# A change to a kernel

A Trainium2 kernel in raw Bass. Each change is traced through the code before it is run; then its result is given, and at the end why.

## The inputs

The reference program's inputs, by name, type and shape:

~~~text
x: float32 [2, 2048, 512]
cond_1024: float32 [2, 512]
L0_cond_Wx: float32 [512, 512]
L0_cond_Wh: float32 [512, 512]
L0_cond_b: float32 [512]
L0_ffn_w1: float32 [2048, 512]
L0_ffn_b1: float32 [2048]
L0_ffn_w2: float32 [512, 2048]
L0_ffn_b2: float32 [512]
~~~

## The kernel

This version passes the check below. Parts that the changes do not touch are left out, as marked.

~~~python
from contextlib import ExitStack
import concourse.bass as bass
from concourse import mybir
ALU = mybir.AluOpType
ACT = mybir.ActivationFunctionType
F32 = mybir.dt.float32
BF16 = mybir.dt.bfloat16
F16 = mybir.dt.float16
U16 = mybir.dt.uint16
I16 = mybir.dt.int16
I32 = mybir.dt.int32
AX_X = mybir.AxisListType.X
AX_XY = mybir.AxisListType.XY
P = 128
BATCH, T, D, F = 2, 2048, 512, 2048
KT = D // P
FT = F // P
COLS = P
CHUNKS = COLS // BATCH
STEPS = T // CHUNKS
# ... lines 21 to 26 left out
WH_SCALE = 256.0
SEAM_TOL = 2.0 ** -17
GTOK = 512
NTOK = BATCH * T
GROUPS = NTOK // GTOK
SLOTS_PER_GROUP = GTOK // COLS
FIRST_GROUP = (STEPS - GUESS) // SLOTS_PER_GROUP
assert FIRST_GROUP * SLOTS_PER_GROUP == STEPS - GUESS == FIXED
X_ORDER = tuple((i + FIRST_GROUP) % GROUPS for i in range(GROUPS))
HALF = GTOK // 2
SUM_BANK, CROSS_BANK = 2, 3
GUESS_FROM = 15
def chain_bank(i):
    return (i + 1) % 2
def guess_of(n):
    step = STEPS - GUESS + (n - GUESS_FROM) // 2
    return step if n >= GUESS_FROM and (n - GUESS_FROM) % 2 == 0 and step < STEPS else None
# ... lines 44 to 50 stand in the diff
    return (g + FIRST_GROUP) % GROUPS
STORED_AT = {5: 0, 6: 3, 7: 0, 3: 3, 0: 0, 1: 1, 2: 2}
# ... lines 53 to 55 left out
QUARTERS = 4
PAIRS = FT // 2
LAST_TURN = GROUPS - 1
UNCHECKED = 2
ACC_RING = 4
LATE = HELD[0]
SCALED_PAIRS = (GROUPS - 1) * PAIRS + LATE // 2
EPS = 1e-8
ROUND = 1.5 * 2.0 ** 23
ACT_MAX = 255.0
# ... lines 66 to 75 stand in the diff
IDLE_BANK = 7
SPARE_BANK, HIDDEN_BANK = 4, 5
STAT_LINKS = 6
def rnn_ffn_program(nc, xT, h0T, wx, wh, bT, w1, b1T, w2, b2T, ident, yT):
    with ExitStack() as ctx:
        def sb(name, shape, dt):
            return ctx.enter_context(nc.sbuf_tensor(name, shape, dt))
# ... lines 83 to 89 stand in the diff
            return area if dtype == F32 else area.bitcast(dtype)
        xw_words = STEPS * KT * COLS
        xw_area = part(0, xw_words)
# ... lines 93 to 98 left out
        x_in = states_flat[:, D:D + KT * NTOK].rearrange("p (g k t) -> p g k t", g=GROUPS, k=KT)
# ... lines 100 to 112 left out
        seam_diff = part(after_fixed + 3584, 512).rearrange("p (k c) -> p k c", k=KT)
        keep_words = FT * GTOK
        keep_at = xw_words + D - keep_words
        assert keep_at + KEPT * keep_words == work + keep_words
# ... lines 117 to 138 stand in the diff
        w2_ints = x_done.bitcast(F16).rearrange("p g k t -> p (g k t)").rearrange(
            "p (i f) -> p i f", i=KT)
        def last_at(f):
            return f if f < HELD[0] else f - len(HELD)
        def last_pair(f):
            return last_keep[:, last_at(f):last_at(f) + 2, :]
        spill = nc.dram_tensor("spill", (SPILL, P, keep_words), F32, kind="Internal").ap()
# ... lines 146 to 168 left out
        s_hid_inv = sb("s_hid_inv", [P, 1], F32)
# ... lines 170 to 176 left out
        scale1 = sb("scale1", [P, FT], F32)
        bias1 = sb("bias1", [P, FT], F32)
        s2 = sb("s2", [P, KT], F32)
        s2_inv = sb("s2_inv", [P, KT], F32)
        s2_bits = sb("s2_bits", [P, KT], F32)
        bq2 = sb("bq2", [P, KT], F32)
        t2 = sb("t2", [P, KT], F32)
        bank = ctx.enter_context(nc.psum_tensor("bank", [P, 8, 512], F32))
        wx_in = [sem(f"wx_in{k}") for k in range(KT)]
        x0_in = [sem(f"x0_in{k}") for k in range(KT)]
# ... lines 187 to 190 left out
        x_landed = [sem(f"x_landed{i}") for i in range(2)]
# ... lines 192 to 199 left out
        w2_turned = sem("w2_turned")
# ... lines 201 to 204 left out
        product = {n: sem(f"product{n}") for n in range(1, 8)}
# ... lines 206 to 240 left out
        acc_ready = sem("acc_ready")
        half_ready = sem("half_ready")
        acc_seen = sem("acc_seen")
        acc_kept = sem("acc_kept")
        spare_kept = sem("spare_kept")
        kept_seen = sem("kept_seen")
        spilled = [sem(f"spilled{n}") for n in range(QUARTERS)]
        fetched = [sem(f"fetched{n}") for n in range(QUARTERS)]
        hid_ready = sem("hid_ready")
        hid_turned = sem("hid_turned")
        hid_row = sem("hid_row")
        hid_spread = sem("hid_spread")
# ... lines 253 to 272 stand in the diff
            return engine.value_load(redo_flag[:, :], min_val=0, max_val=P)
# ... lines 274 to 279 left out
                then()
# ... lines 281 to 287 stand in the diff
            if i < GROUPS - 2:
                free = xw_area[:, X_ORDER[GROUPS - 2 + i % 2] * KT * GTOK:][:, 0:KT * GTOK]
# ... lines 290 to 293 left out
        def xw_part(i, r, t):
            first = X_ORDER[i] * SLOTS_PER_GROUP + t * (SLOTS_PER_GROUP // 2)
            return xw[:, first:first + SLOTS_PER_GROUP // 2, 2 * r:2 * r + 2, :]
        block = ctx.enter_context(nc.Block())
        @block.sync
        def _(sp):
# ... lines 300 to 303 left out
            nc.sync.dma_start(id32[:, :], ident).then_inc(small_in, 16)
# ... lines 305 to 311 stand in the diff
            def w1_piece(i, par):
                return w_in[:, par, :].rearrange("p (a d) -> p a d", a=4), w1_v[i]
            load_x(1, 1, first=True)
# ... lines 315 to 328 left out
            sp.wait_ge(product[3], GROUPS - 1)
            sp.wait_ge(w_in_free, 2 + KT)
# ... lines 331 to 333 left out
            sp.wait_ge(w1_turned, 16 * FT)
            sp.wait_ge(w_in_free, 2 + 2 * KT)
# ... lines 336 to 381 stand in the diff
            nc.gpsimd.dma_start(b1_sb[:, :], b1T).then_inc(b12_in, 16)
# ... lines 383 to 385 left out
            def x_sums(i):
                pool.wait_ge(x_landed[i % 2], i * 8 + 8 * (i % 2))
                if i == GROUPS - 2:
                    pool.wait_ge(xw_acc, KT)
                elif i > 2:
                    pool.wait_ge(product[4], i - 2)
                if i == GROUPS - 1:
                    pool.wait_ge(product[3], 1)
                done = 4 * (i - 1)
                nc.gpsimd.tensor_tensor(x_sum(i, 1), x_part(i, 0, 1), x_part(i, 0, 0),
                                        ALU.subtract).then_inc(x_sums_ready, 1)
                pool.wait_ge(x_sums_ready, done + 1)
                nc.gpsimd.tensor_tensor(x_sum(i, 3), x_part(i, 1, 1), x_part(i, 0, 1),
                                        ALU.subtract).then_inc(x_sums_ready, 1)
                nc.gpsimd.tensor_tensor(x_sum(i, 2), x_part(i, 1, 1), x_sum(i, 1),
                                        ALU.subtract).then_inc(x_sums_ready, 1)
                pool.wait_ge(x_sums_ready, done + 3)
                nc.gpsimd.tensor_tensor(x_sum(i, 4), x_part(i, 1, 0), x_sum(i, 2),
# ... lines 404 to 422 stand in the diff
            pe.wait_ge(idle_set, 1)
            idle_products(IDLE_START, 7, idle_in[:, 0:P], idle_in)
            def half_product(n, at, weights, x_half, first=False):
                for k in range(2):
                    for j in range(2):
                        mm = nc.tensor.matmul(bank[:, at, j * HALF:(j + 1) * HALF],
                                              weights[:, k, j * P:(j + 1) * P], x_half[:, k, :],
                                              start=(first and j == 0 and k == 0), stop=(k == 1),
                                              skip_group_check=True)
# ... lines 432 to 587 left out
            for t in range(1, FIXED + 1):
# ... lines 589 to 595 stand in the diff
            keep_going(IDLE_STATES[2])
            count_seams(0, 3)
            def first_pair(states_in, pair, made, by_k=False, last=False):
                tiles = [(f, k) for f in (2 * pair, 2 * pair + 1) for k in range(KT)]
                if by_k:
                    tiles.sort(key=lambda t: t[1])
                for f, k in tiles:
                    if by_k and f == 0:
                        pe.wait_ge(q_ready, k + 1)
                    mm = nc.tensor.matmul(bank[:, f % 8, :], w1t[:, k, f * P:(f + 1) * P],
                                          states_in[:, k, :], start=(k == 0), stop=(k == KT - 1))
                    if last and f == FT - 2 and k == KT - 1:
                        mm.then_inc(half_ready, 1)
                mm.then_inc(made, 1)
# ... lines 610 to 642 left out
            pe.wait_ge(acc_kept, all_kept - 1)
            pe.wait_ge(hid_ready, 1)
            nc.tensor.transpose(bank[0:1, HIDDEN_BANK, 0:P], s_hid[:, :], id32[:, :]).then_inc(
# ... lines 646 to 648 left out
            nc.tensor.matmul(bank[:, HIDDEN_BANK, P:P + 1], ones[:, :], stat_row[:, 0:1], start=True,
                             stop=True).then_inc(hid_spread, 1)
# ... lines 651 to 701 stand in the diff
                first = X_ORDER[0] * SLOTS_PER_GROUP
                nc.scalar.activation(xw[:, first:first + SLOTS_PER_GROUP, j, :],
                                     bank[:, j, :].rearrange("p (s c) -> p s c", c=COLS),
                                     ACT.Identity, bias=b_sb[:, j:j + 1]).then_inc(xw_kept, 1)
            def keep_half(i, r, t, kept):
                out = xw_part(i, r, t)
                for j in range(2):
                    nc.scalar.activation(
                        out[:, :, j, :], bank[:, chain_bank(i), j * HALF:(j + 1) * HALF].rearrange(
                            "p (s c) -> p s c", c=COLS),
                        ACT.Identity, bias=b_sb[:, 2 * r + j:2 * r + j + 1]).then_inc(kept, 1)
            def keep_p1(i, n):
                guess_around(n)
                act.wait_ge(product[1], i)
# ... lines 716 to 853 left out
            def keep_pair(out, f, first_kept=None):
                for e in range(2):
                    kept = nc.scalar.activation(out[:, e, :], bank[:, (f + e) % 8, :], ACT.Identity,
                                                bias=bq1[:, f + e:f + e + 1],
                                                scale=s1_bits[:, f + e:f + e + 1])
# ... lines 859 to 862 left out
            for turn, g in enumerate(TURNS[:-1]):
# ... lines 864 to 869 left out
                for pair in range(PAIRS):
                    act.wait_ge(acc_ready, turn * PAIRS + pair + 1)
                    if turn >= 2:
                        act.wait_ge(kept_seen, (turn - 2) * PAIRS + pair + 1)
                    if staged and pair % (PAIRS // QUARTERS) == 0:
                        act.wait_ge(spilled[pair * QUARTERS // PAIRS], (staged[-1] + 1) * 16)
                    f = 2 * pair
                    keep_pair(keep[:, at, f:f + 2, :], f)
            for pair in range(PAIRS):
                f = 2 * pair
                if f not in HELD:
                    act.wait_ge(acc_ready, (GROUPS - 1) * PAIRS + pair + 1)
                    if f > HELD[-1]:
                        act.wait_ge(acc_seen, pair - HELD[0] // 2 + 1)
# ... lines 884 to 922 stand in the diff
                ins.then_inc(link, 1)
                dve.wait_ge(link, value)
            nc.vector.memset(idle_in, 0.0).then_inc(idle_set, 1)
            dve.sem_inc(w_in_free, 2)
            W_LINKS = 6
            def begin_integers(g, scales, inverses, absmax, first, n):
                par = g % 2
                dve.wait_ge(w_landed[par], g * 8 + (16 - 8 * par))
                src = w_in[:, par, :].rearrange("p (a d) -> p a d", a=n)
# ... lines 932 to 938 left out
                for a in range(n):
                    last = nc.vector.tensor_scalar(src[:, a, :], src[:, a, :],
# ... lines 941 to 1197 left out
            for turn, g in enumerate(TURNS):
                if turn + AHEAD < GROUPS:
                    quantise(turn + AHEAD)
                for pair in range(LATE // 2 if g == LAST else PAIRS):
                    f = 2 * pair
                    dve.wait_ge(acc_kept, ACC_RING + turn * PAIRS + pair + 1)
                    source = last_pair(f) if g == LAST else keep[:, STORED_AT[g], f:f + 2, :]
# ... lines 1205 to 1207 left out
            for f, width in ((LATE, 2), (LATE + 2, 2), (LATE + 4, 2), (LATE + 6, 1), (LATE + 7, 1)):
# ... lines 1209 to 1212 left out
                last = nc.vector.tensor_reduce(late_max[:, f - LATE:f - LATE + width],
                                               bank[:, f % 8:f % 8 + width, :], AX_X, ALU.max)
                if f != FT - 2:
                    last.then_inc(acc_seen, 1)
            dve.wait_ge(kept_seen, SCALED_PAIRS)
            dve.wait_ge(acc_seen, PAIRS - HELD[0] // 2)
# ... lines 1219 to 1224 left out
            nc.vector.tensor_reduce(stat_row[:, 0:1], bank[0:1, HIDDEN_BANK, 0:P], AX_X,
                                    ALU.max).then_inc(hid_row, 1)
            dve.wait_ge(hid_spread, 1)
# ... lines 1228 to 1276 stand in the diff
            bias_steps(b2_sb, s2_inv, t2)
            quantised_bias(bq2, b2_sb, s2, t2)
# ... lines 1279 to 1305 stand in the diff
        "b_t": by_partition(inputs["L0_cond_b"], KT),
        "w1": np.ascontiguousarray(inputs["L0_ffn_w1"]),
        "b1_t": by_partition(inputs["L0_ffn_b1"], FT),
        "w2": np.ascontiguousarray(inputs["L0_ffn_w2"]),
        "b2_t": by_partition(inputs["L0_ffn_b2"], KT),
        "identity": np.eye(P, dtype=np.float32),
    }
# ... lines 1313 to 1320 stand in the diff
~~~

## The check

Each version is built for the chip and then run in the instruction-level simulator with its race detector on. The run must end, and the outputs must be finite and agree with the reference within bounds. A version can fail by a data race, a semaphore race, a deadlock, NaN or inf, wrong values, a read of memory that it has not written, or a refusal by the build. The simulator fills memory that was never written with NaN and refuses most reads of bytes that still belong to an earlier tile.

## Change 1, to the kernel above

~~~diff
--- before.py
+++ after.py
@@ -44,7 +44,6 @@
 KEPT, SPILL = 4, 3
 LAST = 4
 HELD = (8, 9, 10, 11)
-PLACE = {0: 0, 1: 1, 2: 2, 3: 3, 5: 0, 6: 1, 7: 2}
 SPILLED = (5, 6, 7)
 TURNS = (5, 6, 7, 3, 0, 1, 2, LAST)
 def tokens(g):
@@ -66,10 +65,25 @@
 W_MIN, W_MAX = -128.0, 127.0
 LOWEST = -1.0e30
 BITS_UNIT = 2.0 ** -24
-HQ_RING = 8
-OWN = (0, 4, 8, 12)
-Y_RING = KT
+ORDER = (LAST, 0, 1, 2, 3, 5, 6, 7)
+SECOND = range(1, GROUPS)
+HALF_F = FT // 2
+BLOCKS = ((0, 0), (0, 1), (1, 0), (1, 1))
+B00, B01, B10, B11 = range(4)
+FIRST_ACT, FIRST_DVE = (1, 3, 5, 7), (0, 2, 4, 6)
+PAIRS_ACT, PAIRS_DVE = (0, 2, 4, 6, 7), (1, 3, 5)
 TOGETHER = 3
+SUM_OF = {1: 1, 3: 2, 2: 3, 4: 4}
+def made_by_act(n, p):
+    mine = FIRST_ACT if n == 0 else PAIRS_ACT
+    before = 0 if n == 0 else len(FIRST_ACT) + (n - 1) * len(PAIRS_ACT)
+    return before + sum(o <= p for o in mine)
+def made_by_dve(n, p):
+    mine = FIRST_DVE if n == 0 else PAIRS_DVE
+    before = 0 if n == 0 else len(FIRST_DVE) + (n - 1) * len(PAIRS_DVE)
+    return before + sum(o <= p for o in mine)
+def sums_made(n, m):
+    return 4 * (n - 1) + SUM_OF[m]
 IDLE_START = 7
 IDLE_STATES = (5, 2, 1)
 IDLE_HIDDEN = (4, 1, 3)
@@ -83,7 +97,7 @@
         def sem(name):
             return ctx.enter_context(nc.semaphore(name))
         arena_words = (STEPS * KT * COLS + (1 + STEPS) * D + FT * GTOK
-                       + HQ_RING * GTOK // 2 + GTOK)
+                       + KT * GTOK + GTOK)
         arena = sb("arena", [P, arena_words], F32)
         def part(at, words, dtype=F32):
             area = arena[:, at:at + words]
@@ -117,22 +131,52 @@
         keep_flat = part(keep_at, KEPT * keep_words)
         keep = keep_flat.rearrange("p (g f t) -> p g f t", g=KEPT, f=FT)
         rings = work + keep_words
-        hidden = part(rings, HQ_RING * GTOK // 2, U16).rearrange("p (r t) -> p r t", r=HQ_RING)
-        hq = part(rings, HQ_RING * GTOK // 2, F16).rearrange("p (r t) -> p r t", r=HQ_RING)
+        xb_words = KT * GTOK
+        xb = part(rings, xb_words).rearrange("p (r t j u) -> p r t j u", r=2, t=2, j=2)
         q_first_ints = part(rings, KT * GTOK // 2, U16).rearrange("p (k t) -> p k t", k=KT)
         q_first = part(rings, KT * GTOK // 2, F16).rearrange("p (k t) -> p k t", k=KT)
-        u_own = part(rings + HQ_RING * GTOK // 2, GTOK, I16).rearrange(
-            "p (r t) -> p r t", r=2)
+        u_own = part(rings + xb_words, GTOK, I16).rearrange("p (r t) -> p r t", r=2)
         last_tiles = FT - len(HELD)
         last_keep = part(0, last_tiles * GTOK).rearrange("p (f t) -> p f t", f=last_tiles)
-        xb = part(last_tiles * GTOK, KT * GTOK).rearrange("p (k t) -> p k t", k=KT)
-        y_scaled = part((last_tiles + KT) * GTOK, GTOK)
-        assert (last_tiles + KT + 1) * GTOK <= keep_at
+        assert keep_words + GTOK == keep_at
+        def slot_at(n):
+            g = ORDER[n]
+            return 0 if g in (LAST, SPILLED[0]) else keep_at + (g if g < KEPT else g - SPILLED[1]) * keep_words
+        def hidden_at(n, f):
+            if n == 0:
+                return last_tiles * GTOK + f * GTOK // 2 if f < HALF_F else (f - HALF_F) * GTOK // 2
+            return slot_at(n) + f * GTOK // 2
+        def hidden_ints(n, p):
+            return part(hidden_at(n, 2 * p), GTOK, U16).rearrange("p (e t) -> p e t", e=2)
+        def hidden_tile(f):
+            return part(hidden_at(0, f), GTOK // 2, F16)
+        def hidden_part(n, c, t):
+            half = part(hidden_at(n, c * HALF_F), HALF_F * GTOK // 2, F16)
+            return half.rearrange("p (f t u) -> p f t u", f=HALF_F, t=2)[:, :, t, :]
+        def hidden_sum(n, m):
+            at = slot_at(n) + keep_words // 2 + (m - 1) * HALF_F * HALF // 2
+            return part(at, HALF_F * HALF // 2, F16).rearrange("p (f u) -> p f u", f=HALF_F)
+        def kept_pair(n, p):
+            return part(slot_at(n) + 2 * p * GTOK, 2 * GTOK).rearrange("p (e t) -> p e t", e=2)
         assert Q_SLOT[LAST] * KT * GTOK // 2 >= last_tiles * GTOK
         w1_words = sb("w1_words", [P, KT * F // 2], F32)
         w1t = w1_words[:, :].bitcast(F16).rearrange("p (k f) -> p k f", k=KT)
         wx_sums = w1_words[:, 0:4 * 2 * HALF].rearrange("p (i k n) -> p i k n", i=4, k=2)
         w2t = sb("w2t", [P, FT, D], F16)
+        w2_words = HALF_F * HALF // 2
+        def w2_part(c, r):
+            return w2t[:, c * HALF_F:(c + 1) * HALF_F, r * HALF:(r + 1) * HALF]
+        def w2_sum(m):
+            if m == 3:
+                return w2_part(0, 1)
+            area = w1_words[:, m * w2_words:(m + 1) * w2_words].bitcast(F16)
+            return area.rearrange("p (f n) -> p f n", f=HALF_F)
+        piece_areas = (w1_words[:, 3 * w2_words:3 * w2_words + GTOK],
+                       w1_words[:, 3 * w2_words + GTOK:3 * w2_words + 2 * GTOK],
+                       part(keep_words, GTOK), part(rings + xb_words, GTOK))
+        assert 3 * w2_words + 2 * GTOK == KT * F // 2
+        def piece(b):
+            return piece_areas[b].rearrange("p (j u) -> p j u", j=2)
         w1_ints = w2t
         x_done = x_in[:, X_ORDER[2]:X_ORDER[2] + 2]
         assert X_ORDER[3] == X_ORDER[2] + 1
@@ -253,20 +297,26 @@
         sums_scale_ready = sem("sums_scale_ready")
         scales1_ready = sem("scales1_ready")
         scales2_ready = sem("scales2_ready")
-        relu_ready = sem("relu_ready")
+        hid_act = sem("hid_act")
+        hid_dve = sem("hid_dve")
         own_rounded = sem("own_rounded")
-        own_ready = sem("own_ready")
-        hq_used = sem("hq_used")
-        y_acc = sem("y_acc")
-        y_half = sem("y_half")
-        y_ready = sem("y_ready")
-        xb_landed = [sem(f"xb_landed{k}") for k in range(KT)]
-        xb_begun = sem("xb_begun")
-        xb_ready = sem("xb_ready")
-        y_stored = [sem(f"y_stored{k}") for k in range(KT)]
-        xT_v = xT.rearrange("(k p) (g t) -> g p k t", p=P, t=GTOK)
-        yT_v = yT.rearrange("(k p) (g t) -> g k p t", p=P, t=GTOK)
-        xTk_v = xT.rearrange("(k p) (g t) -> g k p t", p=P, t=GTOK)
+        hid_sums = sem("hid_sums")
+        w2_sums = sem("w2_sums")
+        w2_last_sum = sem("w2_last_sum")
+        plain_ready = sem("plain_ready")
+        second = {m: sem(f"second{m}") for m in range(1, 8)}
+        piece_kept = [sem(f"piece_kept{b}") for b in range(KT)]
+        piece_added = [sem(f"piece_added{b}") for b in range(KT)]
+        out_ready = {b: sem(f"out_ready{b}") for b in (B00, B01, B11)}
+        xb_landed = [sem(f"xb_landed{b}") for b in range(KT)]
+        y_stored = [sem(f"y_stored{b}") for b in range(KT)]
+        x_v = xT.rearrange("g p (b u) -> g p b u", b=KT)
+        y_v = yT.rearrange("g p (b u) -> g b p u", b=KT)
+        def x_block(g, b):
+            if tokens(g) != X_ORDER[0]:
+                return x_v[tokens(g)][:, b, :].rearrange("p (j u) -> p j u", j=2)
+            r, t = BLOCKS[b]
+            return x_v[tokens(g)].rearrange("p (r j) (t u) -> r t p j u", r=2, t=2)[r, t]
         w1_v = w1.rearrange("(i a p) d -> i p a d", a=4, p=P)
         w2_v = w2.rearrange("(i p) f -> i p f", p=P)
         def load_flag(engine):
@@ -281,7 +331,7 @@
         def wx_part(c, r):
             return wx_sb[:, 2 * c:2 * c + 2, r * HALF:(r + 1) * HALF]
         def x_part(i, c, t):
-            return x_in[:, X_ORDER[i], 2 * c:2 * c + 2, t * HALF:(t + 1) * HALF]
+            return x_in[:, X_ORDER[i], 2 * c + t, :].rearrange("p (k u) -> p k u", k=2)
         def x_sum(i, n):
             if n == 3:
                 return x_part(i, 0, 1)
@@ -305,7 +355,7 @@
             def load_x(i, par, first=False):
                 if not first:
                     sp.wait_ge(x_landed[par], (i - 2) * 8 if par == 0 else (i - 1) * 8)
-                nc.sync.dma_start(x_in[:, X_ORDER[i]], xT_v[X_ORDER[i]]).then_inc(x_landed[par], 16)
+                nc.sync.dma_start(x_in[:, X_ORDER[i]], x_v[X_ORDER[i]]).then_inc(x_landed[par], 16)
             def load_w(g, par, piece):
                 sp.wait_ge(w_in_free, g + 1)
                 nc.sync.dma_start(*piece).then_inc(w_landed[par], 16)
@@ -336,46 +386,74 @@
             for i in range(KT):
                 nc.sync.dma_start_transpose(w2t[:, :, i * P:(i + 1) * P],
                                             w2_ints[:, i, :]).then_inc(w2_turned, 16)
-            piece = keep_words // QUARTERS
+            quarter = keep_words // QUARTERS
             per = PAIRS // QUARTERS
             for s, g in enumerate(SPILLED):
                 for n in range(QUARTERS):
                     sp.wait_ge(acc_kept, ACC_RING + s * PAIRS + (n + 1) * per)
                     if s > 0:
                         sp.wait_ge(spilled[n], 16 * s)
-                    at = STORED_AT[g] * keep_words + n * piece
-                    nc.sync.dma_start(spill[s, :, n * piece:(n + 1) * piece],
-                                      keep_flat[:, at:at + piece]).then_inc(spilled[n], 16)
+                    at = STORED_AT[g] * keep_words + n * quarter
+                    nc.sync.dma_start(spill[s, :, n * quarter:(n + 1) * quarter],
+                                      keep_flat[:, at:at + quarter]).then_inc(spilled[n], 16)
             def fetch(s, quarters):
-                sp.wait_ge(relu_ready, (s + 1) * (PAIRS - len(OWN)))
-                sp.wait_ge(own_ready, (s + 1) * len(OWN))
                 for n in quarters:
                     sp.wait_ge(spilled[n], 16 * SPILL)
                     if s > 0:
                         sp.wait_ge(fetched[n], 16 * s)
-                    at = PLACE[SPILLED[s]] * keep_words + n * piece
-                    nc.sync.dma_start(keep_flat[:, at:at + piece],
-                                      spill[s, :, n * piece:(n + 1) * piece]).then_inc(fetched[n], 16)
-            def store(g):
-                for d in range(KT):
-                    sp.wait_ge(y_ready, Y_RING + g * KT + d + 1)
-                    nc.sync.dma_start(yT_v[tokens(g), d], xb[:, d]).then_inc(y_stored[d], 16)
-            def load_again(g):
-                for d in range(KT):
-                    sp.wait_ge(y_stored[d], g * 16)
-                    nc.sync.dma_start(xb[:, d], xTk_v[tokens(g), d]).then_inc(xb_landed[d], 16)
-            sp.wait_ge(acc_ready, GROUPS * PAIRS)
-            for d in range(KT):
-                nc.sync.dma_start(xb[:, d], xTk_v[tokens(0), d]).then_inc(xb_landed[d], 16)
-            for g in range(2 * SPILL):
-                store(g)
-                load_again(g + 1)
-                fetch(g // 2, (0, 1) if g % 2 == 0 else (2, 3))
-            store(GROUPS - 2)
-            load_again(GROUPS - 1)
-            store(GROUPS - 1)
-            for d in range(KT):
-                sp.wait_ge(y_stored[d], 16 * GROUPS)
+                    nc.sync.dma_start(part(slot_at(KEPT + 1 + s) + n * quarter, quarter),
+                                      spill[s, :, n * quarter:(n + 1) * quarter]).then_inc(fetched[n], 16)
+            def store(n, b):
+                nc.sync.dma_start(y_v[tokens(ORDER[n]), b],
+                                  xb[:, b // 2, b % 2]).then_inc(y_stored[b], 16)
+            def load_again(n, b):
+                if n < GROUPS:
+                    if n > 0:
+                        sp.wait_ge(y_stored[b], 16 * n)
+                    nc.sync.dma_start(xb[:, b // 2, b % 2],
+                                      x_block(ORDER[n], b)).then_inc(xb_landed[b], 16)
+            for b in range(KT):
+                load_again(0, b)
+            sp.wait_ge(hid_act, made_by_act(0, PAIRS))
+            sp.wait_ge(hid_dve, made_by_dve(0, PAIRS))
+            fetch(0, (1, 2))
+            sp.wait_ge(plain_ready, KT)
+            fetch(0, (0, 3))
+            for b in range(KT):
+                sp.wait_ge(piece_added[2 * (b // 2)], 1)
+                sp.wait_ge(piece_added[2 * (b // 2) + 1], 1)
+                store(0, b)
+                if b % 2 == 1:
+                    load_again(1, b - 1)
+                    load_again(1, b)
+            sp.wait_ge(out_ready[B00], 1)
+            store(1, B00)
+            load_again(2, B00)
+            for n in SECOND:
+                if n > 1:
+                    sp.wait_ge(out_ready[B01], n - 1)
+                    store(n - 1, B01)
+                    load_again(n, B01)
+                s = (n - 2) // 2 + 1
+                if s in range(1, SPILL):
+                    sp.wait_ge(second[3], s)
+                    fetch(s, (2 * (n % 2),))
+                sp.wait_ge(out_ready[B11], n)
+                store(n, B11)
+                load_again(n + 1, B11)
+                sp.wait_ge(piece_added[B10], n + 1)
+                store(n, B10)
+                load_again(n + 1, B10)
+                if n < GROUPS - 2:
+                    sp.wait_ge(out_ready[B00], n + 1)
+                    store(n + 1, B00)
+                    load_again(n + 2, B00)
+                if s in range(1, SPILL):
+                    fetch(s, (2 * (n % 2) + 1,))
+            sp.wait_ge(out_ready[B01], GROUPS - 1)
+            store(GROUPS - 1, B01)
+            for b in range(KT):
+                sp.wait_ge(y_stored[b], 16 * GROUPS)
         @block.gpsimd
         def _(pool):
             nc.gpsimd.dma_start(states[:, 0, :, 0:BATCH], h0T).then_inc(h0_in, 16)
@@ -404,19 +482,36 @@
                                         ALU.subtract).then_inc(x_sums_ready, 1)
             for i in range(1, GROUPS):
                 x_sums(i)
-            pool.wait_ge(scales2_ready, 1)
-            with pool.Fori(0, GROUPS) as g:
-                for d in range(KT):
-                    pool.wait_ge(xb_landed[d], g * 16 + 16)
-                    pool.sem_inc(xb_begun, 1)
-                    nc.gpsimd.tensor_scalar(xb[:, d], xb[:, d], bq2[:, d:d + 1], None,
-                                            ALU.add).then_inc(xb_ready, 1)
+            pool.wait_ge(w2_turned, 16 * KT)
+            pool.wait_ge(acc_ready, GROUPS * PAIRS)
+            nc.gpsimd.tensor_tensor(w2_sum(0), w2_part(0, 1), w2_part(1, 1),
+                                    ALU.add).then_inc(w2_sums, 1)
+            pool.wait_ge(w2_sums, 1)
+            nc.gpsimd.tensor_tensor(w2_sum(1), w2_sum(0), w2_part(0, 0),
+                                    ALU.subtract).then_inc(w2_sums, 1)
+            nc.gpsimd.tensor_tensor(w2_sum(2), w2_part(0, 0), w2_part(0, 1),
+                                    ALU.subtract).then_inc(w2_sums, 1)
+            for d in range(KT):
+                tile = xb[:, d // 2, :, d % 2, :]
+                pool.wait_ge(xb_landed[2 * (d // 2)], 16)
+                pool.wait_ge(xb_landed[2 * (d // 2) + 1], 16)
+                pool.wait_ge(piece_kept[d], 1)
+                nc.gpsimd.tensor_tensor(tile, tile, piece(d), ALU.add).then_inc(piece_added[d], 1)
+            def add_piece(n, b):
+                block = xb[:, b // 2, b % 2]
+                pool.wait_ge(xb_landed[b], 16 * (n + 1))
+                pool.wait_ge(piece_kept[b], n + 1)
+                nc.gpsimd.tensor_tensor(block, block, piece(b), ALU.add).then_inc(piece_added[b], 1)
+            add_piece(1, B00)
+            for n in SECOND:
+                add_piece(n, B11)
+                if n < GROUPS - 1:
+                    add_piece(n + 1, B00)
+                add_piece(n, B01)
+                add_piece(n, B10)
         @block.tensor
         def _(pe):
             pe.sem_inc(acc_kept, ACC_RING)
-            pe.sem_inc(hq_used, HQ_RING)
-            pe.sem_inc(y_ready, Y_RING)
-            pe.sem_inc(y_half, 1)
             def idle_products(n, at, weights, source):
                 for _ in range(n):
                     nc.tensor.matmul(bank[:, at, :], weights, source, start=True, stop=True)
@@ -589,7 +684,7 @@
                 fix_step(t)
             pe.wait_ge(w2_turned, 16 * KT)
             def keep_going(n, at=IDLE_BANK):
-                idle_products(n, at, w1t[:, 0, 0:P], w1t[:, 0, 0:GTOK])
+                idle_products(n, at, w2t[:, 0, 0:P], w2t[:, 0, 0:GTOK])
             pe.wait_ge(fixed_ready, 2 * (FIXED - 1))
             keep_going(IDLE_STATES[0])
             spread_stat(0, lambda: keep_going(IDLE_STATES[1]))
@@ -651,51 +746,94 @@
             keep_going(IDLE_HIDDEN[2], SPARE_BANK)
             pe.wait_ge(acc_kept, all_kept)
             pe.wait_ge(scales1_ready, 1)
-            def second_product(g, f, d):
+            def plain_product(f, d):
                 return nc.tensor.matmul(bank[:, 4 + d, :], w2t[:, f, d * P:(d + 1) * P],
-                                        hq[:, f % HQ_RING, :], start=(f == 0), stop=(f == FT - 1))
-            def wait_hidden(g, f):
-                first = f - f % 2
-                mine = sum(o < first for o in OWN)
-                if first in OWN:
-                    pe.wait_ge(own_ready, g * len(OWN) + mine + 1)
+                                        hidden_tile(f), start=(f == 0), stop=(f == FT - 1))
+            def wait_hidden(n, p):
+                pe.wait_ge(hid_act, made_by_act(n, p))
+                pe.wait_ge(hid_dve, made_by_dve(n, p))
+            for f in range(FT - TOGETHER):
+                if f // 2 in FIRST_DVE:
+                    pe.wait_ge(hid_dve, made_by_dve(0, f // 2))
                 else:
-                    pe.wait_ge(relu_ready, g * (PAIRS - len(OWN)) + first // 2 - mine + 1)
-            def opening_products(g):
-                for f in range(2):
-                    wait_hidden(g, f)
-                    for d in range(KT - 1):
-                        if f == 0:
-                            pe.wait_ge(y_ready, g * KT + d + 1)
-                        second_product(g, f, d)
-                pe.wait_ge(y_half, g + 1)
-                for f in range(2):
-                    second_product(g, f, KT - 1).then_inc(hq_used, 1)
-            def last_products(g):
+                    pe.wait_ge(hid_act, made_by_act(0, f // 2))
                 for d in range(KT):
-                    for f in range(FT - TOGETHER, FT):
-                        if d == 0:
-                            wait_hidden(g, f)
-                        mm = second_product(g, f, d)
-                        if d == KT - 1:
-                            mm.then_inc(hq_used, 1)
-                    if d < KT - 1:
-                        mm.then_inc(y_acc, 1)
-            def second_products(g):
-                opening_products(g)
-                for f in range(2, FT - TOGETHER):
-                    wait_hidden(g, f)
-                    for d in range(KT):
-                        mm = second_product(g, f, d)
-                    mm.then_inc(hq_used, 1)
-                last_products(g)
-            with pe.Fori(0, GROUPS) as g:
-                second_products(g)
+                    plain_product(f, d)
+            wait_hidden(0, PAIRS - 1)
+            for d in range(KT):
+                for f in range(FT - TOGETHER, FT):
+                    mm = plain_product(f, d)
+                mm.then_inc(plain_ready, 1)
+            def quarter_product(m, at, weights, values, first=False):
+                for k in range(HALF_F):
+                    for j in range(2):
+                        mm = nc.tensor.matmul(bank[:, at, j * HALF:(j + 1) * HALF],
+                                              weights[:, k, j * P:(j + 1) * P], values[:, k, :],
+                                              start=(first and j == 0 and k == 0),
+                                              stop=(k == HALF_F - 1), skip_group_check=True)
+                mm.then_inc(second[m], 1)
+            def second1(n):
+                wait_hidden(n, HALF_F // 2 - 1)
+                if n > 2:
+                    pe.wait_ge(piece_kept[B10], n - 1)
+                quarter_product(1, chain_bank(n), w2_part(0, 0), hidden_part(n, 0, 0), first=True)
+            def second2(n):
+                wait_hidden(n, PAIRS - 1)
+                if n > 1:
+                    pe.wait_ge(out_ready[B00], n - 1)
+                quarter_product(2, SUM_BANK, w2_part(1, 0), hidden_part(n, 1, 0), first=True)
+            def second6(n):
+                pe.wait_ge(w2_sums, 2)
+                pe.wait_ge(hid_sums, sums_made(n, 2))
+                pe.wait_ge(piece_kept[B00], n + 1)
+                quarter_product(6, chain_bank(n), w2_sum(1), hidden_sum(n, 2))
+            def second7(n):
+                pe.wait_ge(w2_sums, 3)
+                pe.wait_ge(hid_sums, sums_made(n, 3))
+                pe.wait_ge(piece_kept[B01], n + 1)
+                quarter_product(7, chain_bank(n), w2_sum(2), hidden_sum(n, 3))
+            def second5(n):
+                pe.wait_ge(hid_sums, sums_made(n, 1))
+                if n > 1:
+                    pe.wait_ge(out_ready[B01], n - 1)
+                quarter_product(5, CROSS_BANK, w2_sum(0), hidden_sum(n, 1), first=True)
+            def second4(n):
+                pe.wait_ge(hid_sums, sums_made(n, 4))
+                pe.wait_ge(piece_kept[B11], n + 1)
+                quarter_product(4, chain_bank(n), w2_part(1, 1), hidden_sum(n, 4))
+            def second3(n):
+                pe.wait_ge(w2_last_sum, 1)
+                pe.wait_ge(out_ready[B11], n)
+                quarter_product(3, CROSS_BANK, w2_sum(3), hidden_part(n, 1, 1))
+            second1(1)
+            second2(1)
+            for n in range(1, GROUPS - 2):
+                second6(n)
+                second1(n + 1)
+                second7(n)
+                second5(n)
+                second4(n)
+                second2(n + 1)
+                second3(n)
+            n = GROUPS - 2
+            second6(n)
+            second1(n + 1)
+            second7(n)
+            second5(n)
+            second4(n)
+            second3(n)
+            n = GROUPS - 1
+            second6(n)
+            second5(n)
+            second7(n)
+            second2(n)
+            second4(n)
+            second3(n)
         @block.scalar
         def _(act):
-            x0_v = xTk_v[X_ORDER[0]]
             for k in range(KT):
-                nc.scalar.dma_start(x_in[:, X_ORDER[0], k, :], x0_v[k]).then_inc(x0_in[k], 16)
+                nc.scalar.dma_start(x_in[:, X_ORDER[0], k, :],
+                                    x_v[X_ORDER[0]][:, k, :]).then_inc(x0_in[k], 16)
             act.wait_ge(small_in, 32)
             def keep_direct(j):
                 act.wait_ge(xw_acc, j + 1)
@@ -884,39 +1022,73 @@
                     keep_pair(last_keep[:, last_at(f):last_at(f) + 2, :], f,
                               first_kept=spare_kept if f % 8 == SPARE_BANK and f > HELD[-1] else None)
             act.wait_ge(scales1_ready, 1)
-            def relus(g, source, fetches=None, first=False):
-                for f in range(0, FT, 2):
-                    if f == 4 and not first:
-                        scale_output(g - 1)
-                    if f in OWN:
-                        continue
-                    if fetches is not None:
-                        act.wait_ge(fetched[f * QUARTERS // FT], fetches * 16)
-                    act.wait_ge(hq_used, g * FT + f + 2)
-                    if source is None and f in HELD:
-                        for e in range(2):
-                            made = nc.scalar.activation(
-                                hidden[:, (f + e) % HQ_RING, :], bank[:, (f + e) % 8, :], ACT.Relu,
-                                bias=bias1[:, f + e:f + e + 1], scale=scale1[:, f + e:f + e + 1])
-                    else:
-                        src = last_pair(f) if source is None else source(f)
-                        made = nc.scalar.activation(hidden[:, f % HQ_RING:f % HQ_RING + 2, :], src,
-                                                    ACT.Relu, scale=s_hid_inv[:, 0:1])
-                    made.then_inc(relu_ready, 1)
-            def scale_output(g):
-                d = KT - 1
-                act.wait_ge(hq_used, HQ_RING + g * FT + FT)
-                act.wait_ge(y_ready, Y_RING + g * KT)
-                nc.scalar.mul(y_scaled[:, :], bank[:, 4 + d, :],
-                              s2_bits[:, d:d + 1]).then_inc(y_half, 1)
-            relus(0, lambda f: keep[:, 0, f:f + 2, :], first=True)
+            def first_hidden(p):
+                f = 2 * p
+                if p >= HALF_F // 2:
+                    act.wait_ge(hid_dve, made_by_dve(0, 0))
+                if f in HELD:
+                    for e in range(2):
+                        made = nc.scalar.activation(
+                            hidden_ints(0, p)[:, e, :], bank[:, (f + e) % 8, :], ACT.Relu,
+                            bias=bias1[:, f + e:f + e + 1], scale=scale1[:, f + e:f + e + 1])
+                else:
+                    made = nc.scalar.activation(hidden_ints(0, p), last_pair(f), ACT.Relu,
+                                                scale=s_hid_inv[:, 0:1])
+                made.then_inc(hid_act, 1)
+            def hidden_pair(n, p):
+                if n not in SECOND:
+                    return
+                if n > KEPT:
+                    act.wait_ge(fetched[p // 2], 16 * (n - KEPT))
+                if p // 2 in PAIRS_DVE:
+                    act.wait_ge(hid_dve, made_by_dve(n, p // 2))
+                nc.scalar.activation(hidden_ints(n, p), kept_pair(n, p), ACT.Relu,
+                                     scale=s_hid_inv[:, 0:1]).then_inc(hid_act, 1)
+            def keep_plain(d):
+                act.wait_ge(plain_ready, d + 1)
+                nc.scalar.activation(piece_areas[d], bank[:, 4 + d, :], ACT.Identity,
+                                     bias=bq2[:, d:d + 1],
+                                     scale=s2_bits[:, d:d + 1]).then_inc(piece_kept[d], 1)
+            def keep_piece(n, b, product):
+                r = b // 2
+                act.wait_ge(second[product], n)
+                act.wait_ge(piece_added[b], n)
+                for j in range(2):
+                    d = 2 * r + j
+                    kept = nc.scalar.activation(
+                        piece(b)[:, j, :], bank[:, chain_bank(n), j * HALF:(j + 1) * HALF],
+                        ACT.Identity, bias=bq2[:, d:d + 1], scale=s2_bits[:, d:d + 1])
+                kept.then_inc(piece_kept[b], 1)
+            first_hidden(1)
+            first_hidden(3)
             act.wait_ge(scales2_ready, 1)
-            with act.Fori(1, LAST) as g:
-                relus(g, lambda f: keep[:, g, f:f + 2, :])
-            relus(LAST, None)
-            with act.Fori(SPILLED[0], GROUPS) as g:
-                relus(g, lambda f: keep[:, g - SPILLED[0], f:f + 2, :],
-                      fetches=g - (SPILLED[0] - 1))
+            first_hidden(5)
+            first_hidden(7)
+            for p in PAIRS_ACT:
+                hidden_pair(1, p)
+            hidden_pair(2, 0)
+            for d in range(KT):
+                keep_plain(d)
+            keep_piece(1, B00, 1)
+            hidden_pair(2, 2)
+            hidden_pair(2, 4)
+            for n in range(1, GROUPS - 1):
+                keep_piece(n, B01, 6)
+                if n == 1:
+                    hidden_pair(2, 6)
+                    hidden_pair(2, 7)
+                keep_piece(n + 1, B00, 1)
+                keep_piece(n, B11, 7)
+                hidden_pair(n + 2, 0)
+                hidden_pair(n + 2, 2)
+                keep_piece(n, B10, 4)
+                hidden_pair(n + 2, 4)
+                hidden_pair(n + 2, 6)
+                hidden_pair(n + 2, 7)
+            n = GROUPS - 1
+            keep_piece(n, B01, 6)
+            keep_piece(n, B11, 7)
+            keep_piece(n, B10, 4)
         @block.vector
         def _(dve):
             def linked(ins, link, value):
@@ -1228,49 +1400,55 @@
             chain(nc.vector.tensor_scalar(s_hid[:, :], bank[:, HIDDEN_BANK, P:P + 1], EPS,
                                           1.0 / ACT_MAX, ALU.max, ALU.mult))
             linked(nc.vector.reciprocal(s_hid_inv[:, :], s_hid[:, :]), scales1_ready, 1)
-            def output(g, tiles, last=False):
-                for d in tiles:
-                    dve.wait_ge(xb_ready, g * KT + d + 1)
-                    if d == KT - 1 and not last:
-                        dve.wait_ge(y_half, 1 + g + 1)
-                        nc.vector.tensor_tensor(xb[:, d], y_scaled[:, :], xb[:, d],
-                                                ALU.add).then_inc(y_ready, 1)
-                        continue
-                    if d < KT - 1:
-                        dve.wait_ge(y_acc, g * (KT - 1) + d + 1)
-                    else:
-                        dve.wait_ge(hq_used, HQ_RING + g * FT + FT)
-                    nc.vector.scalar_tensor_tensor(
-                        out=xb[:, d], in0=bank[:, 4 + d, :], scalar=s2_bits[:, d:d + 1],
-                        in1=xb[:, d], op0=ALU.mult, op1=ALU.add).then_inc(y_ready, 1)
-            def hidden_pair(g, f, source):
-                dve.wait_ge(hq_used, g * FT + f + 2)
-                nc.vector.tensor_scalar(hidden[:, f % HQ_RING:f % HQ_RING + 2, :], source,
-                                        s_hid_inv[:, :], 0.0, ALU.mult,
-                                        ALU.max).then_inc(own_ready, 1)
-            def held_pair(g, f):
-                for e in range(2):
-                    nc.vector.tensor_scalar(u_own[:, e, :], bank[:, (f + e) % 8, :],
-                                            scale1[:, f + e:f + e + 1], bias1[:, f + e:f + e + 1],
-                                            ALU.mult, ALU.add).then_inc(own_rounded, 1)
-                dve.wait_ge(own_rounded, 2)
-                dve.wait_ge(hq_used, g * FT + f + 2)
-                nc.vector.tensor_scalar(hidden[:, f % HQ_RING:f % HQ_RING + 2, :], u_own[:, :, :], 0.0,
-                                        ACT_MAX, ALU.max, ALU.min).then_inc(own_ready, 1)
-            def hidden_group(g, source, fetches=None):
-                for f in OWN:
-                    if f == 4:
-                        output(g - 1, range(KT - 1))
-                    if f == 8:
-                        output(g - 1, range(KT - 1, KT))
-                    if fetches is not None:
-                        dve.wait_ge(fetched[f * QUARTERS // FT], fetches * 16)
-                    if source is None and f in HELD:
-                        held_pair(g, f)
-                    else:
-                        hidden_pair(g, f, last_pair(f) if source is None else source(f))
-            for f in OWN[:2]:
-                hidden_pair(0, f, keep[:, 0, f:f + 2, :])
+            def first_hidden(p):
+                f = 2 * p
+                if f in HELD:
+                    for e in range(2):
+                        nc.vector.tensor_scalar(u_own[:, e, :], bank[:, (f + e) % 8, :],
+                                                scale1[:, f + e:f + e + 1], bias1[:, f + e:f + e + 1],
+                                                ALU.mult, ALU.add).then_inc(own_rounded, 1)
+                    dve.wait_ge(own_rounded, 2)
+                if p >= HALF_F // 2:
+                    dve.wait_ge(hid_act, made_by_act(0, 1))
+                if f in HELD:
+                    made = nc.vector.tensor_scalar(hidden_ints(0, p), u_own[:, :, :], 0.0, ACT_MAX,
+                                                   ALU.max, ALU.min)
+                else:
+                    made = nc.vector.tensor_scalar(hidden_ints(0, p), last_pair(f), s_hid_inv[:, :],
+                                                   0.0, ALU.mult, ALU.max)
+                made.then_inc(hid_dve, 1)
+            def hidden_pair(n, p):
+                if n not in SECOND:
+                    return
+                if n > KEPT:
+                    dve.wait_ge(fetched[p // 2], 16 * (n - KEPT))
+                if p // 2 in PAIRS_ACT:
+                    dve.wait_ge(hid_act, made_by_act(n, p // 2))
+                nc.vector.tensor_scalar(hidden_ints(n, p), kept_pair(n, p), s_hid_inv[:, :], 0.0,
+                                        ALU.mult, ALU.max).then_inc(hid_dve, 1)
+            def hidden_sums(n):
+                dve.wait_ge(hid_act, made_by_act(n, PAIRS - 1))
+                dve.wait_ge(hid_dve, made_by_dve(n, PAIRS - 1))
+                def difference(m, a, b):
+                    nc.vector.tensor_tensor(hidden_sum(n, m), a, b, ALU.subtract).then_inc(hid_sums, 1)
+                difference(1, hidden_part(n, 0, 1), hidden_part(n, 0, 0))
+                difference(3, hidden_part(n, 1, 1), hidden_part(n, 0, 1))
+                dve.wait_ge(hid_sums, sums_made(n, 1))
+                difference(2, hidden_part(n, 1, 1), hidden_sum(n, 1))
+                dve.wait_ge(hid_sums, sums_made(n, 2))
+                difference(4, hidden_part(n, 1, 0), hidden_sum(n, 2))
+            def add_out(n, b, at, product):
+                dve.wait_ge(second[product], n)
+                dve.wait_ge(piece_added[b], n + 1)
+                for j in range(2):
+                    d = 2 * (b // 2) + j
+                    block = xb[:, b // 2, b % 2, j, :]
+                    added = nc.vector.scalar_tensor_tensor(
+                        out=block, in0=bank[:, at, j * HALF:(j + 1) * HALF],
+                        scalar=s2_bits[:, d:d + 1], in1=block, op0=ALU.mult, op1=ALU.add)
+                added.then_inc(out_ready[b], 1)
+            first_hidden(0)
+            first_hidden(2)
             chain(nc.vector.tensor_scalar(s2[:, :], w2_scale[:, :], s_hid[:, :], None, ALU.mult))
             chain(nc.vector.reciprocal(s2_inv[:, :], s2[:, :]))
             chain(nc.vector.tensor_scalar(s2_bits[:, :], s2[:, :], 1.0 / BITS_UNIT, None, ALU.mult))
@@ -1279,27 +1457,50 @@
             chain(nc.vector.tensor_scalar(scale1[:, :], s1_bits[:, :], s_hid_inv[:, :], None, ALU.mult))
             chain(nc.vector.tensor_scalar(bias1[:, :], bq1[:, :], s_hid_inv[:, :], None, ALU.mult))
             dve.sem_inc(scales2_ready, 1)
-            for f in OWN[2:]:
-                hidden_pair(0, f, keep[:, 0, f:f + 2, :])
-            with dve.Fori(1, LAST) as g:
-                hidden_group(g, lambda f: keep[:, g, f:f + 2, :])
-            hidden_group(LAST, None)
-            with dve.Fori(SPILLED[0], GROUPS) as g:
-                hidden_group(g, lambda f: keep[:, g - SPILLED[0], f:f + 2, :],
-                             fetches=g - (SPILLED[0] - 1))
-            output(GROUPS - 1, range(KT), last=True)
+            first_hidden(4)
+            first_hidden(6)
+            for p in PAIRS_DVE:
+                hidden_pair(1, p)
+            hidden_sums(1)
+            dve.wait_ge(plain_ready, KT)
+            dve.wait_ge(w2_sums, 3)
+            nc.vector.tensor_tensor(w2_sum(3), w2_part(1, 0), w2_sum(1),
+                                    ALU.subtract).then_inc(w2_last_sum, 1)
+            for p in PAIRS_DVE:
+                hidden_pair(2, p)
+            add_out(1, B00, SUM_BANK, 2)
+            for n in range(1, GROUPS - 1):
+                if n > 1:
+                    add_out(n - 1, B01, CROSS_BANK, 3)
+                hidden_sums(n + 1)
+                add_out(n, B11, CROSS_BANK, 5)
+                hidden_pair(n + 2, 1)
+                hidden_pair(n + 2, 3)
+                if n < GROUPS - 2:
+                    add_out(n + 1, B00, SUM_BANK, 2)
+                hidden_pair(n + 2, 5)
+            n = GROUPS - 1
+            add_out(n - 1, B01, CROSS_BANK, 3)
+            add_out(n, B11, CROSS_BANK, 5)
+            add_out(n, B00, SUM_BANK, 2)
+            add_out(n, B01, CROSS_BANK, 3)
 def kernel(**inputs):
     import numpy as np
     import concourse.bacc as bacc
     from concourse.bass_utils import run_bass_kernel_spmd
-    def steps_first(a):
-        a = np.asarray(a).reshape(BATCH, CHUNKS, STEPS, D)
-        return np.ascontiguousarray(a.transpose(3, 2, 1, 0).reshape(D, NTOK))
+    def by_blocks(a):
+        a = np.asarray(a).reshape(BATCH, CHUNKS, STEPS, D).transpose(3, 2, 1, 0)
+        a = a.reshape(2, 2, P, GROUPS, 2, HALF).transpose(3, 2, 0, 4, 1, 5)
+        out = np.array(a)
+        first = X_ORDER[0]
+        out = out.reshape(GROUPS, P, KT * GTOK)
+        out[first] = a[first].transpose(0, 1, 3, 2, 4).reshape(P, KT * GTOK)
+        return np.ascontiguousarray(out)
     def by_partition(a, tiles):
         return np.ascontiguousarray(np.asarray(a).reshape(tiles, P).T)
     h0 = np.asarray(inputs["cond_1024"]).T.reshape(KT, P, BATCH).transpose(1, 0, 2)
     arrays = {
-        "x_t": steps_first(inputs["x"]),
+        "x_t": by_blocks(inputs["x"]),
         "h0_t": np.ascontiguousarray(h0),
         "wx": np.ascontiguousarray(inputs["L0_cond_Wx"]),
         "wh": np.ascontiguousarray(inputs["L0_cond_Wh"]),
@@ -1313,8 +1514,9 @@
     nc = bacc.Bacc("TRN2", target_bir_lowering=False, num_devices=1)
     args = [nc.dram_tensor(name, a.shape, mybir.dt.from_np(a.dtype), kind="ExternalInput").ap()
             for name, a in arrays.items()]
-    y_t = nc.dram_tensor("y_t", (D, NTOK), F32, kind="ExternalOutput").ap()
+    y_t = nc.dram_tensor("y_t", (GROUPS, P, KT * GTOK), F32, kind="ExternalOutput").ap()
     rnn_ffn_program(nc, *args, y_t)
     result = run_bass_kernel_spmd(nc, [arrays], core_ids=[0])
-    y = result.results[0]["y_t"].reshape(D, STEPS, CHUNKS, BATCH).transpose(3, 2, 1, 0)
+    y = result.results[0]["y_t"].reshape(GROUPS, P, 2, 2, 2, HALF).transpose(2, 4, 1, 0, 3, 5)
+    y = y.reshape(D, STEPS, CHUNKS, BATCH).transpose(3, 2, 1, 0)
     return np.ascontiguousarray(y.reshape(BATCH, T, D))
~~~

### Trace

1. The hunks, in diff order.
- Constants: `PLACE`, `HQ_RING`, `OWN` and `Y_RING` go. `ORDER`, `BLOCKS`, the pair lists and the counting helpers come.
- Arena: the term 8*512/2 = 2048 becomes KT*GTOK = 2048.
- Layout: `xb` moves to `rings`; `hidden_at`, `hidden_sum`, `kept_pair`, `w2_sum` and `piece_areas` are new.
- Semaphores: `hid_act`, `hid_dve`, `hid_sums`, `w2_sums`, `second`, `piece_kept`, `piece_added`, `out_ready`, `xb_landed`, `y_stored`.
- `x_part` and `load_x` follow a new DRAM order.
- Sync: fetches, stores and reloads are rewritten per block.
- Pool: w2 sums and piece additions.
- PE: `keep_going` reads `w2t`; one plain group, then seven products per group in banks 0 to 3.
- ACT and DVE: hidden pairs, kept pieces, sums, output additions.
- Host: input and output layouts.

2. Do the seven products form the right blocks? Let A11, A12, A21, A22 be `w2_part(0,0)`, `(1,0)`, `(0,1)`, `(1,1)`. Then `w2_sum(0)` = A21+A22, `w2_sum(1)` = that − A11, `w2_sum(2)` = A11−A21, `w2_sum(3)` = A12−`w2_sum(1)`. The hidden sums are T1, T2, T3 and a negated T4. The chain bank holds P1, then +P6, +P7, +P4', kept for B00, B01, B11, B10. Bank 2 adds P2 to B00. Bank 3 adds P5 to B11 and P5+P3 to B01. These are the Winograd sums, so the algebra holds.

3. Does the half-bank start lose a sum? Only `first and j == 0 and k == 0` starts. The Trainium skill, on PSUM, says a first matmul clears the written bits of its whole bank in the quadrants it writes, and a later flagless matmul overwrites where the bit is clear. The j = 1 half at k = 0 therefore overwrites and then accumulates.

4. Are bank reads ordered against writes? `second6(n)` waits `piece_kept[B00] >= n+1`, `second7` waits B01, `second4` waits B11, and `second1(n+1)` waits `piece_kept[B10] >= n` for the other chain bank. At n = 1, `second1(2)` skips that wait, but bank 1 was last read by the DVE held pair, which the plain products awaited. Bank 3: `second3(n)` waits `out_ready[B11] >= n`, and `second5(n)` waits `out_ready[B01] >= n-1`. These close.

5. Does a hidden pair overwrite kept data still unread? For n >= 1, pair p writes words 512p to 512p+511 of its slot, inside kept pair p//2. Pair 1 (DVE) waits for ACT pair 0; pair 2 (ACT) waits for DVE pair 1; pair 5 waits for ACT pair 2; pairs 6 and 7 wait for DVE pair 3. Pair 0 overlaps its own source, on ACT, with the output address at or behind the input. For n = 0, tiles 8 to 15 fill words 0 to 2047, over last tiles 0 to 3. ACT waits `hid_dve >= 1` and DVE waits `hid_act >= 1`. All are covered.

6. Do fetches land over live data? `fetch(0, (1, 2))` fills words 2048 to 6143 after four ACT and four DVE first pairs. Quarters 0 and 3 wait `plain_ready` 4. The fetch for s = 1 goes to the slot of n = 1 after `second[3] >= 1`, the last PE work of that group. At s = 2 the bound is 2. Quarters come at n = 2, 3 for s = 1 and n = 4, 5 for s = 2, so all are issued before the hidden pairs of n = 6 and 7 need them.

7. Are the w2 sums safe? They occupy words 0 to 3071 of `w1_words`; pieces 0 and 1 take 3072 to 4095. Pool waits `acc_ready` 64, and `keep_going` no longer reads `w1t`. `w2_sum(3)` overwrites `w2_part(0,1)` only after `plain_ready` 4 and `w2_sums` 3. No reader of the old part remains.

8. Are reloads of `xb` ordered with its additions? At n = 0, pieces are added in d layout over both blocks of a row pair, and SP waits both `piece_added` values before each store. Block reloads wait `y_stored[b] >= 16*n`, pool waits `xb_landed[b] >= 16*(n+1)`, and DVE waits `piece_added[b] >= n+1`. The ordering is present for each.

9. Is every block stored as often as the final wait demands? `sp.wait_ge(y_stored[b], 16 * GROUPS)` demands 128, eight stores at 16 each.
- B01: `store(0, B01)`; `store(n - 1, B01)` for n = 2 to 7 gives 1 to 6; after the loop `store(GROUPS - 1, B01)`. Eight.
- B11: store 0, then n = 1 to 7. Eight.
- B10: store 0, then n = 1 to 7. Eight.
- B00: store 0; `store(1, B00)` before the loop; then `store(n + 1, B00)` under `if n < GROUPS - 2`, that is n < 6. Trips n = 1 to 5 store 2, 3, 4, 5, 6. At n = 6 and n = 7 the branch is skipped. That is seven.

10. Could another line issue the store of group 7's B00? The loaded side reaches 7: at n = 5, `load_again(n + 2, B00)` loads it. DVE's closing `add_out(n, B00, SUM_BANK, 2)` raises `out_ready[B00]` to 7. On SP, however, the lines after the loop wait `out_ready[B01]` and store only B01. `y_stored` is raised solely inside `store`, and every call to it stands in this hunk. No wait for `out_ready[B00]` at 7 exists either.

11. The final loop begins with b = 0, which is B00. Its semaphore ends at 7*16 = 112 and the wait asks for 128. SP stays there for ever, although all other engines can finish. The last B00 block of the output would also be unwritten, but the hang comes first.

12. Does anything stop the run earlier? At the tail, PE's `second2(7)` waits `out_ready[B00] >= 6`, which DVE's trip n = 5 supplies, and `hidden_pair(7, 7)` waits quarter 3, fetched at the end of SP's trip n = 5. SP's trip n = 7 waits `out_ready[B11]` 7 and `piece_added[B10]` 8, both reachable. No earlier failure was found in the printed lines.

13. The missing eighth B00 store is certain on every schedule and outranks any possible race. The forecast is a hang: Sync waits on `y_stored[B00]` for 128 with only 112 ever posted.

Verdict before the run: it deadlocks (chance of passing: 3 in 100).

### Result

The version failed with a data race.

~~~text
RaceCondition: Single-core race (core 0)
READ(arena) without proper synchronization with prior op WRITE(arena) which is Activation instruction #412, but this READ is only synchronized with Activation instructions through #411.
Prior Instruction I-4451 : ACT Activation wait:S[acc_seen]>=4 out=[dt.float32@arena_set+5120:[[44032, 128], [1, 512]]] in=[dt.float32@bank_set+3072:[[4096, 128], [1, 512]], dt.float32@bq1_set+14:[[16, 128], [1, 1]], dt.float32@s1_bits_set+14:[[16, 128], [1, 1]], 0] func=ActivationFunctionType.Identity 
Current Instruction I-4461 : ACT Activation wait:S[hid_dve]>=1 out=[dt.uint16@arena_set+3072:[[88064, 128], [1, 1024]]] in=[dt.float32@arena_set+5120:[[44032, 128], [1, 1024]], 0, dt.float32@s_hid_inv_set:[[1, 128], [1, 1]], 0] func=ActivationFunctionType.Relu  update:S[hid_act]++1
~~~

## Trying a fix

The message says that ACT reads word 5120 while synchronized with its own work only through #411. I-4451 (#412) is `keep_pair` for f = 14, e = 0: bank 6, `bq1` column 14, `last_keep` tile 10. I-4461 is the change's `first_hidden(7)`, reading `last_pair(14)`. The path to `scales1_ready` runs through PE's `acc_kept >= all_kept - 1`, which likely covers pair 6 only. The old first group read `keep[:, 0]` instead. ACT needs the final `acc_kept` count: ring 4, plus 64 pairs, less 2 held, is 66. One wait before `first_hidden(1)` covers every `last_pair` read there; DVE's pair 6 is already covered through `hid_spread`. Trace step 9's separate fault also stands: seven B00 stores post 112 of 128, so group 7 needs its store after `out_ready[B00]` reaches 7.

~~~diff
--- before.py
+++ after.py
@@ -451,4 +451,6 @@
                 if s in range(1, SPILL):
                     fetch(s, (2 * (n % 2) + 1,))
+            sp.wait_ge(out_ready[B00], GROUPS - 1)
+            store(GROUPS - 1, B00)
             sp.wait_ge(out_ready[B01], GROUPS - 1)
             store(GROUPS - 1, B01)
@@ -1023,4 +1025,5 @@
                               first_kept=spare_kept if f % 8 == SPARE_BANK and f > HELD[-1] else None)
             act.wait_ge(scales1_ready, 1)
+            act.wait_ge(acc_kept, ACC_RING + GROUPS * PAIRS - len(HELD) // 2)
             def first_hidden(p):
                 f = 2 * p
~~~

ACT's wait for 66 follows all its keeps in program order, so it cannot block them and it orders #412 and #413 before the read. The added store brings `y_stored[B00]` to 128 and writes the missing block after DVE's last addition. The main risk is that the left-out lines of `keep_pair` count `acc_kept` differently; a later race hidden by this early stop is also possible. The recounted waits otherwise close, so passing is likely. Chance of passing: 77 in 100.

The patched version failed with a data race.

~~~text
RaceCondition: Single-core race (core 0)
WRITE(arena) without proper synchronization with prior op READ(arena) which is Activation instruction #414, but this WRITE is only synchronized with Activation instructions through #413.
Prior Instruction I-4457 : ACT Activation wait:S[acc_kept]>=66 out=[dt.uint16@arena_set+13312:[[88064, 128], [1, 1024]]] in=[dt.float32@arena_set+1024:[[44032, 128], [1, 1024]], 0, dt.float32@s_hid_inv_set:[[1, 128], [1, 1]], 0] func=ActivationFunctionType.Relu  update:S[hid_act]++1
Current Instruction I-4464 : ACT Activation wait:S[hid_dve]>=1 out=[dt.uint16@arena_set+3072:[[88064, 128], [1, 1024]]] in=[dt.float32@arena_set+5120:[[44032, 128], [1, 1024]], 0, dt.float32@s_hid_inv_set:[[1, 128], [1, 1]], 0] func=ActivationFunctionType.Relu  update:S[hid_act]++1
~~~

### A second try, on top of the first

The first fault is gone: ACT now waits `acc_kept >= 66`, and another fault that it hid shows. Whether the B00 store suffices is untested. I-4457 (#414) is `first_hidden(1)`, reading words 1024 to 2047. I-4464 is `first_hidden(7)`, writing uint16 3072, words 1536 to 2047; it awaits `hid_dve >= 1` but not ACT's own read, so sync ends at #413. ACT must wait `hid_act >= 1`. Trace step 5 took program order for cover. The change's `hidden_pair` repeats the slip: ACT pair 4 writes words 2048 to 2559 of kept pair 2, read by ACT; DVE pair 3 writes words 1536 to 2047 of kept pair 1, read by DVE. Each needs its own engine's count; pair 0 overlaps only itself. DVE's first pairs are likely covered by the `chain` waits.

~~~diff
--- before.py
+++ after.py
@@ -1030,4 +1030,5 @@
                 if p >= HALF_F // 2:
                     act.wait_ge(hid_dve, made_by_dve(0, 0))
+                    act.wait_ge(hid_act, made_by_act(0, 1))
                 if f in HELD:
                     for e in range(2):
@@ -1046,4 +1047,6 @@
                 if p // 2 in PAIRS_DVE:
                     act.wait_ge(hid_dve, made_by_dve(n, p // 2))
+                elif p > 0:
+                    act.wait_ge(hid_act, made_by_act(n, p // 2))
                 nc.scalar.activation(hidden_ints(n, p), kept_pair(n, p), ACT.Relu,
                                      scale=s_hid_inv[:, 0:1]).then_inc(hid_act, 1)
@@ -1428,4 +1431,6 @@
                 if p // 2 in PAIRS_ACT:
                     dve.wait_ge(hid_act, made_by_act(n, p // 2))
+                else:
+                    dve.wait_ge(hid_dve, made_by_dve(n, p // 2))
                 nc.vector.tensor_scalar(hidden_ints(n, p), kept_pair(n, p), s_hid_inv[:, :], 0.0,
                                         ALU.mult, ALU.max).then_inc(hid_dve, 1)
~~~

Every new wait names a count that the same engine has already issued: `first_hidden(1)`, ACT pair 2 and DVE pair 1 precede their waiters, so none can deadlock. ACT pair 0 is excluded, since it would wait for itself. Same-engine overlaps of the printed hidden pairs, sums and pieces are then ordered. What remains is a fault in the untested tail, the moved `xb` over left-out uses, or the bounds on values. Chance of passing: 80 in 100.

The patched version passed the check.

The passing run confirms the 66 wait, the eighth B00 store and the own-engine waits together, though not on a chip; no run tested the `hidden_pair` waits or the store alone. The patch cures the faults and keeps the change. It gives up overlap of `first_hidden(1)`, (3) and (5) with the last keeps; only `first_hidden(7)` needs that wait. The first try's "covers pair 6 only" is too narrow: that wait reaches every keep through pair 6. Its "The recounted waits otherwise close" was false, as the second race shows. Both 66 and `chain` rest on left-out lines.

## Why change 1 failed

The rule comes from the messages: the checker does not take ACT's program order as synchronisation between two activations, for a read after a write or for a write after a read. The later instruction needs a wait that reaches the earlier one's completion, or an explicit drain between the two.

PE's full `acc_kept, all_kept` reaches ACT only through `plain_ready`, later than the read. In the passing kernel, LAST's relus came in group 4 and waited on `hq_used`, raised by products behind that full wait.

The second fault is the reverse order. Hidden values used to go to a ring of their own, guarded by `hq_used`; the change writes them over the kept data that hidden pairs read, so a pair also needs a wait that reaches its own engine's earlier read where that engine was the reader.

Chip harm is unclear and not run. The Trainium skill reports, in its VectorE page, stale same-engine reads for consecutive VectorE operations and for a ScalarE accumulator output, whereas at the first fault several ACT instructions and cross-engine waits intervene.

The trace in hindsight. Step 5 went wrong. It asked only whether hidden outputs overwrite unread data, named waits on the other engine, passed over overwrites within one engine (ACT after ACT, DVE after DVE), and ended "All are covered." The second run contradicts that. It also never asked who writes the source `last_pair(f)` of the first group. Following `all_kept - 1` upstream of `scales1_ready` would have shown that the final `keep_pair` is left out.

Step 12's "No earlier failure was found" rested on those gaps. Step 13 is false where it says that the missing store "outranks any possible race" and forecasts a hang: the run was stopped by a race.

Steps 9 to 11 recount the B00 stores correctly. That fault is real but lies after both races, and the patched version adds the store. The hang itself was never run.

To carry over. When a change moves a consumer earlier on the engine that produced its data, or lets an engine overwrite what it has just read, follow the semaphores to see whether they include the completion of that earlier write or read; a wait at total minus one leaves the final write unordered for this checker.
